# A change to a kernel

A Trainium2 kernel in raw Bass. Each change is traced through the code before it is run; then its result is given, and at the end why.

## The inputs

The reference program's inputs, by name, type and shape:

~~~text
L0_attn_x: float32 [4, 1024, 128]
L0_attn_ln_gamma: float32 [128]
L0_attn_ln_beta: float32 [128]
L0_attn_w_qkv: float32 [128, 3072]
L0_attn_w_out: float32 [1024, 128]
L0_attn_b_out: float32 [128]
L0_ffn_w_gate: float32 [352, 128]
L0_ffn_w_up: float32 [352, 128]
L0_ffn_w_down: float32 [128, 352]
~~~

## The kernel

This version passes the check below. Parts that the changes do not touch are left out, as marked.

~~~python
import itertools
from contextlib import ExitStack
import numpy as np
import concourse.bass as bass
from concourse import mybir
F32 = mybir.dt.float32
F32R = mybir.dt.float32r
I32 = mybir.dt.int32
ALU = mybir.AluOpType
ACT = mybir.ActivationFunctionType
AX = mybir.AxisListType
PART = 128
BATCH, TOKENS, D = 4, 1024, 128
HEADS, HD = 16, 64
INNER = HEADS * HD
FFN = 352
BLOCK = 16
EPS = 1e-5
SCALE = HD ** -0.5
TILES = BATCH * TOKENS // PART
TPB = TOKENS // PART
PPB = HEADS // 2
PAIRS = BATCH * PPB
JT = TOKENS // PART
CH = 512
RING = 8
STEPS = 2 * JT
HALF = TPB // 2
SETS = 3
FIRST_KEYS = 2
QUARTER = CH // 2
KSL = [(0, 128), (128, 128), (256, FFN - 256)]
GT = 4
GROUPS = TILES // GT
ROUND_C = 1.5 * 2.0 ** 22
TIES_DOWN = 1.0 - 2.0 ** -22
EXPONENT = 0x7F800000
RSQRT_SEED = 0x5F3759DF
# ... lines 39 to 41 left out
def each(scale, blocks):
    return scale[:, 0:blocks].unsqueeze(2).broadcast_to([PART, blocks, BLOCK])
def block_program(nc, ctx, x_d, gamma_d, beta_d, wqkv_d, wout_d, bout_d, wg_d, wu_d, wd_d,
                  cos_d, sin_d, ident_d, sums_d, recips_d, out_d):
    def sb(name, shape, dt=F32):
        return ctx.enter_context(nc.sbuf_tensor(name, shape, dt))
    def sem(name):
        return ctx.enter_context(nc.semaphore(name))
    resid = sb("resid", [PART, TILES, D])
# ... lines 51 to 57 left out
    bout = sb("bout", [PART, D])
    wqkv = sb("wqkv", [PART, 2, 3, PART])
    wout = sb("wout", [PART, D])
    kq = sb("kq", [PART, 4, TOKENS])
    raw, swp = [kq[:, 1], kq[:, 3]], [kq[:, 0], kq[:, 2]]
    sin_part = sb("sin_part", [PART, 2, TOKENS])
    heads = sb("heads", [PART, SETS, 2, 2, TOKENS], F32R)
    max_rows = sb("max_rows", [PART, TOKENS], F32R)
    one_rows = sb("one_rows", [PART, PART], F32R)
    mask = sb("mask", [PART, HALF])
    v = sb("v", [PART, 2, JT, PART])
    negmax = sb("negmax", [PART, 2, 2, HALF, 2])
    maxcol = sb("maxcol", [PART, 2, PART])
    probs = sb("probs", [PART, RING, 2, CH])
    first_sum = sb("first_sum", [PART, 2, 2, CH])
    psum_keys = sb("psum_keys", [PART, 2, 2, CH])
    sums = sb("sums_kept", [PART, 2, QUARTER])
    oT = sb("oT", [PART, 2, TOKENS])
# ... lines 76 to 82 stand in the diff
    qrecip = sb("qrecip", [PART, 96])
    qscale = sb("qscale", [PART, 96])
    wgT = sb("wgT", [PART, FFN])
    wuT = sb("wuT", [PART, FFN])
    wdT = sb("wdT", [PART, 3, D])
# ... lines 88 to 95 stand in the diff
    yT = xnT
    y_exp = xn[:, :, :].rearrange("p (g t) d -> p g (t d)", g=2)
    y_val = [xnT[:, g * CH:(g + 1) * CH] for g in range(GROUPS)]
    tanh_all, h_all = ([probs_flat[:, (2 * i + q) * GT * FFN:(2 * i + q + 1) * GT * FFN] for q in range(2)]
                    for i in range(2))
    hT = probs_flat[:, 4 * GT * FFN:4 * GT * FFN + GT * 3 * PART]
    h_exp = [t[:, :].rearrange("p c a n -> p (c a n)")[:, 0:GT * FFN] for t in (psum_keys, first_sum)]
    st = [ctx.enter_context(nc.psum_tensor(f"st{i}", [PART, 2, CH], F32)) for i in range(2)]
    mx = ctx.enter_context(nc.psum_tensor("mx", [PART, 2, CH], F32))
    ms = ctx.enter_context(nc.psum_tensor("ms", [PART, CH], F32))
    po = ctx.enter_context(nc.psum_tensor("po", [PART, CH], F32))
    halves = [st[0][:, c] for c in range(2)]
    gate_up, hT_banks = [mx, st[1]], [ms, po]
    ln_in, tables_in, bout_in = sem("ln_in"), sem("tables_in"), sem("bout_in")
    x_in, ffw_in = [sem(f"x{b}_in") for b in range(BATCH)], sem("ffw_in")
    step = sem("step")
    const_done, one_rows_done = sem("const_done"), sem("one_rows_done")
    bias_added = sem("bias_added")
    xn_done, xnT_ps, xnT_done = sem("xn_done"), sem("xnT_ps"), sem("xnT_done")
    wq_done, wT_ps, wT_done = sem("wq_done"), sem("wT_ps"), sem("wT_done")
    pair_in, wout_in = [sem("even_pair_in"), sem("odd_pair_in")], sem("wout_in")
    mx_full, mx_free, ms_full, ms_free = (sem(n) for n in ("mx_full", "mx_free", "ms_full", "ms_free"))
    po_copied = sem("po_copied")
    cos_done, swap_in = sem("cos_done"), [sem("swap_k_in"), sem("swap_q_in")]
    rotated, hi_done, lo_done = sem("rotated"), sem("hi_done"), sem("lo_done")
    mask_done, key_part = sem("mask_done"), sem("key_part")
    maxcol_done = sem("maxcol_done")
# ... lines 123 to 128 stand in the diff
    h_val_done, hq_done, hT_ps, hT_done = sem("h_val_done"), sem("hq_done"), sem("hT_ps"), sem("hT_done")
    down_ps, y_done, stored, pool_step = sem("down_ps"), sem("y_done"), sem("stored"), sem("pool_step")
    UNITS = (
        (("K", 0),), (("K", 1), ("S", 1)), (("K", 2), ("B", 1)), (("K", 3),),
        (("V", 0),), (("V", 1), ("S", 0)), (("O", 0), ("B", 0)), (("O", 1),))
    def target(P, kind, u):
        return P + {"K": 2, "V": 1, "O": -1, "B": int(u == 0), "S": -u}[kind]
# ... lines 136 to 138 left out
    FIRST, LAST_P = -2, PAIRS
    def batch_unit(P, d):
        if P % PPB == 5 and P < PAIRS - PPB and d in (3, 4):
            return [("X", P // PPB + 1, d - 3)]
        if P % PPB == 4 and PPB < P < PAIRS and d in (3, 4):
            return [("Y", 2 * (P // PPB - 1) + d - 3, 0)]
        return []
    def units_at(P, d):
        return [(kind, target(P, kind, u), u) for kind, u in UNITS[d]
                if 0 <= target(P, kind, u) < PAIRS] + batch_unit(P, d)
    order = [unit for P in range(FIRST, LAST_P + 1) for d in range(JT) for unit in units_at(P, d)]
    order += [("Y", GROUPS - 2, 0), ("Y", GROUPS - 1, 0)]
    order_of = {unit: n for n, unit in enumerate(order)}
    def filled(engine, unit):
        engine.wait_ge(ms_full, order_of[unit] + 1)
    def read_out(engine, unit):
# ... lines 155 to 160 stand in the diff
            if P in after:
                after[P]()
    def over_groups(group, after={}):
        for g in range(GROUPS):
            group(g, g % 2)
            if g in after:
                after[g]()
    def present(P):
        return 0 <= P < PAIRS
    block = ctx.enter_context(nc.Block())
    @block.sync
    def _(sp):
        def load_x(b):
            sp.dma_start(resid[:, b * TPB:(b + 1) * TPB, :], x_d[b].rearrange("(t p) d -> p t d", p=PART))\
              .then_inc(x_in[b], 16)
# ... lines 176 to 184 left out
        sp.dma_start(w_raw[:, 6 * D:6 * D + FFN], wd_d).then_inc(ffw_in, 16)
        def load_pair(X):
# ... lines 187 to 190 left out
            sp.dma_start(wqkv[:, X % 2, :, :],
                         wqkv_d.rearrange("d (s c) -> d s c", s=3)[:, :, w_at:w_at + PART])\
              .then_inc(pair_in[X % 2], 16)
# ... lines 194 to 209 left out
        def return_reciprocals(F, c):
# ... lines 211 to 215 left out
            for a in range(2):
                sp.dma_start(rsum[HD * a:HD * a + HD, bass.ts(c, CH)],
                             recips_d[c, a * CH:(a + 1) * CH].partition_broadcast(HD)).then_inc(recips_in, 16)
        def pair(P):
            F, L = P - 1, P + 2
# ... lines 221 to 242 left out
        for g in range(GROUPS):
            sp.wait_ge(y_done, g + 1)
            sp.dma_start(out_d[g * GT:(g + 1) * GT, :, :].rearrange("t p d -> p t d"),
                         resid[:, g * GT:(g + 1) * GT, :]).then_inc(stored, 16)
        sp.wait_ge(stored, 16 * GROUPS)
    @block.gpsimd
    def _(pool):
# ... lines 250 to 254 left out
        for a in range(2):
            nc.gpsimd.memset(one_rows[HD * a:HD * a + HALF, :].bitcast(F32), 1.0).then_inc(one_rows_done, 1)
        pool.wait_ge(one_rows_done, 2)
        def add_step(P, i):
# ... lines 259 to 261 left out
            wait(pool, exp_done, STEPS * P + i + 1)
            if jt == FIRST_KEYS + 1:
                if P > 0:
                    filled(pool, ("S", P - 1, c))
                first = probs[:, (STEPS * P + i - 1) % RING]
            else:
                pool.wait_ge(key_sum, keys_added(P, c) + jt - FIRST_KEYS - 1)
# ... lines 269 to 293 stand in the diff
            t = resid[:, b * TPB:(b + 1) * TPB, :]
            nc.gpsimd.tensor_tensor(t, t, bout[:, :].unsqueeze(1).broadcast_to([PART, TPB, D]), ALU.add)\
              .then_inc(bias_added, 1)
        def normalise(F, c):
            pool.wait_ge(recips_in, 32 * (2 * F + c) + 32)
            pool.wait_ge(po_copied, 2 * F + c + 1)
            t = oT[:, F % 2, bass.ts(c, CH)]
            nc.gpsimd.tensor_tensor(t, t, rsum[:, bass.ts(c, CH)], ALU.mult).then_inc(norm_done, 1)
        def rope_add(L, s):
            pool.wait_ge(cos_done, 4 * L + 2 * s + 2)
            pool.wait_ge(swap_in[s], 64 * L + 64)
            nc.gpsimd.tensor_tensor(raw[s], raw[s], swp[s], ALU.add).then_inc(rotated, 1)
        def rope_lo(L, s):
            pool.wait_ge(hi_done, 2 * L + s + 1)
            nc.gpsimd.tensor_tensor(heads[:, L % SETS, s, 1], raw[s], heads[:, L % SETS, s, 0].bitcast(F32), ALU.subtract)\
              .then_inc(lo_done, 1)
        def pair(P):
            F, N, L = P - 1, P + 1, P + 2
            b = (P + 3) // PPB
            for i in range(STEPS):
                if i == 0 and b < BATCH and P == max(PPB * b - 3, 0):
# ... lines 315 to 324 stand in the diff
                    rope_add(L, 0)
                if i == 9 and present(F):
                    normalise(F, 1)
                if i == 11 and present(L):
                    rope_add(L, 1)
                if i == 12 and present(L):
                    rope_lo(L, 0)
                if present(P):
                    add_step(P, i)
        round_weights()
        over_pairs(pair)
# ... lines 336 to 342 stand in the diff
        for c in range(2):
            act.wait_ge(xnT_ps, c + 1)
            nc.scalar.activation(xnT[:, bass.ts(c, CH)], halves[c], ACT.Identity, bias=beta[:, 0:1],
                                 scale=gamma[:, 0:1]).then_inc(xnT_done, 1)
        def ffn_weights():
            for m, wT in enumerate((wgT, wuT)):
                act.wait_ge(wT_ps, m + 1)
                nc.scalar.activation(wT[:, :], st[1][:, m, 0:FFN], ACT.Copy).then_inc(wT_done, 1)
            act.wait_ge(wT_ps, 3)
            nc.scalar.activation(wdT[:, 0:2, :].rearrange("p c d -> p (c d)"), halves[0][:, 0:2 * D], ACT.Copy)\
# ... lines 353 to 358 stand in the diff
                                 bias=beta[:, 0:1], scale=gamma[:, 0:1]).then_inc(ms_free, 1)
        def y_evac(g):
            filled(act, ("Y", g, 0))
            nc.scalar.activation(yT[:, g * CH:(g + 1) * CH], ms[:, :], ACT.Copy).then_inc(ms_free, 1)
        def exp(P, i):
            step_n = STEPS * P + i
            act.wait_ge(st_ps, step_n + 1)
# ... lines 366 to 372 left out
            nc.scalar.activation(probs[:, step_n % RING], st[step_n % 2][:, :], ACT.Exp, scale=SCALE)\
              .then_inc(exp_done, 1)
        def v_evac(N, u):
            filled(act, ("V", N, u))
# ... lines 377 to 383 left out
        def po_copy(F, c):
# ... lines 385 to 387 left out
            nc.scalar.activation(oT[:, F % 2, bass.ts(c, CH)], po[:, :], ACT.Copy).then_inc(po_copied, 1)
# ... lines 389 to 392 left out
        def pair(P):
            F, L = P - 1, P + 2
            for d in range(JT):
# ... lines 396 to 398 left out
                if d == 5 and present(L):
# ... lines 400 to 402 left out
                if d == 7 and present(L):
                    hi(L, 1)
                for kind, X, u in units_at(P, d):
                    if kind == "V":
                        v_evac(X, u)
                if d == 0 and present(F):
                    po_copy(F, 1)
                if d == 4 and present(P):
                    po_copy(P, 0)
                for kind, X, u in units_at(P, d):
                    if kind == "S":
                        sum_copy(X, u)
                    if kind == "X":
# ... lines 416 to 421 stand in the diff
                wait(act, gu_ps, GT * g + t + 1)
                nc.scalar.activation(tanh_all[q][:, t * FFN:(t + 1) * FFN], gate_up[t % 2][:, 0, 0:FFN], ACT.Tanh,
                                     scale=0.5).then_inc(tanh_done, 1)
        def copy_hT(g):
            kn = KSL[2][1]
            for t in range(GT):
                wait(act, hT_ps, GT * g + t + 1)
                at = t * 3 * PART
                nc.scalar.activation(hT[:, at:at + 2 * PART], hT_banks[t % 2][:, 0:2 * PART], ACT.Copy)
                nc.scalar.activation(hT[0:kn, at + 2 * PART:at + 3 * PART], hT_banks[t % 2][0:kn, 2 * PART:3 * PART],
                                     ACT.Copy).then_inc(hT_done, 1)
        def group(g, q):
            gate_tanh(g, q, (2, 3))
            if g < GROUPS - 1:
                gate_tanh(g + 1, 1 - q, (0, 1))
# ... lines 437 to 443 stand in the diff
        chain = [0]
        def link(ins):
            ins.then_inc(step, 1)
            chain[0] += 1
            dve.wait_ge(step, chain[0])
        def rsqrt(y, t, a):
            link(nc.vector.tensor_scalar(y.bitcast(I32), t.bitcast(I32), 1, None, ALU.logical_shift_right))
            link(nc.vector.tensor_scalar(y.bitcast(I32), y.bitcast(I32), -1.0, float(RSQRT_SEED),
                                         ALU.mult, ALU.add))
            for _ in range(3):
# ... lines 454 to 463 stand in the diff
            mean, var, tmp0, tmp1, tmp2, rstd = columns(b)
            me, se, mo, so = (ln_stats[:, b * TPB:(b + 1) * TPB, i] for i in (1, 2, 4, 5))
            dve.wait_ge(step, chain[0])
            link(nc.vector.tensor_tensor(mean, me, mo, ALU.add))
            link(nc.vector.tensor_scalar(mean, mean, 0.5, None, ALU.mult))
            link(nc.vector.tensor_tensor(tmp0, me, mo, ALU.subtract))
            link(nc.vector.scalar_tensor_tensor(tmp0, tmp0, 0.25, tmp0, ALU.mult, ALU.mult))
            link(nc.vector.tensor_tensor(var, se, so, ALU.add))
            link(nc.vector.scalar_tensor_tensor(var, var, 1.0 / D, tmp0, ALU.mult, ALU.add))
            link(nc.vector.tensor_scalar(tmp0, var, EPS, None, ALU.add))
        def first_root(b):
            mean, var, tmp0, tmp1, tmp2, rstd = columns(b)
            rsqrt(rstd, tmp0, tmp1)
        def second_root(b):
            mean, var, tmp0, tmp1, tmp2, rstd = columns(b)
            link(nc.vector.tensor_tensor(tmp1, rstd, rstd, ALU.mult))
            link(nc.vector.tensor_tensor(tmp0, tmp1, var, ALU.mult))
            link(nc.vector.tensor_scalar(tmp0, tmp0, EPS, None, ALU.add))
            rsqrt(tmp2, tmp0, tmp1)
            link(nc.vector.tensor_tensor(rstd, rstd, tmp2, ALU.mult))
        def blocked(y):
            return y.rearrange("p (b k) -> p b k", k=BLOCK)
        def block_scales(x, scale, blocks):
            am, sc, rs = (b[:, 0:blocks] for b in (amax, scale, qrecip))
            link(nc.vector.tensor_reduce(am, blocked(x), AX.X, ALU.max, apply_absolute_value=True))
            link(nc.vector.tensor_scalar(sc, am, 1.0 / 6.0, 1e-12, ALU.mult, ALU.max))
            link(nc.vector.reciprocal(rs, sc))
            link(nc.vector.tensor_scalar(rs, rs, TIES_DOWN, None, ALU.mult))
        def scaled(x, val, blocks):
            return nc.vector.tensor_tensor(blocked(val), blocked(x), each(qrecip, blocks), ALU.mult)
        def exponents(val, exp):
            return nc.vector.tensor_scalar(exp.bitcast(I32), val.bitcast(I32), EXPONENT, None, ALU.bitwise_and)
        def round_and_scale(val, exp, scale, blocks):
            link(nc.vector.tensor_tensor(val, val, exp, ALU.add))
            link(nc.vector.tensor_tensor(val, val, exp, ALU.subtract))
            return nc.vector.tensor_tensor(blocked(val), blocked(val), each(scale, blocks),
# ... lines 500 to 521 stand in the diff
        def quantise_weights():
            dve.wait_ge(ffw_in, 16 * 7)
            block_scales(w_raw[:, 0:W_COLS], qscale, W_COLS // BLOCK)
            link(scaled(w_raw[:, 0:W_COLS], w_quant[:, 0:W_COLS], W_COLS // BLOCK))
            link(exponents(w_quant[:, 0:W_COLS], w_work[:, 0:W_COLS]))
            rounding_constants(w_work[:, 0:W_COLS]).then_inc(w_val_done, 1)
        def row_maxima(N, u):
# ... lines 529 to 531 left out
            nc.vector.tensor_reduce(negmax[:, t // HALF, :, t % HALF, half], banks[:, :], AX.X, ALU.max, negate=True)\
              .then_inc(mx_free, 1)
        def max_columns(N, c):
            dve.wait_ge(mx_free, 16 * N + 8 * c + 8)
            nc.vector.tensor_reduce(maxcol[:, c].rearrange("p (a k) -> p a k", a=2)[:, :, 0:HALF], negmax[:, c], AX.X,
                                    ALU.min).then_inc(maxcol_done, 1)
        def spread_maxima(N, c):
# ... lines 539 to 542 left out
            nc.vector.tensor_tensor(max_rows[:, bass.ts(c, CH)].rearrange("p (t q) -> p t q", t=HALF),
                                    ms[:, 0:PART].unsqueeze(1).broadcast_to(tiles),
                                    mask[:, :].unsqueeze(2).broadcast_to(tiles), ALU.mult).then_inc(ms_free, 1)
        def first_keys(P, c, a):
# ... lines 547 to 549 left out
            nc.vector.tensor_reduce(first_sum[:, c, a], probs[:, 0:FIRST_KEYS, a].rearrange("p r n -> p n r"), AX.X,
                                    ALU.add).then_inc(key_part, 1)
        def rope_parts(L, u):
# ... lines 553 to 558 left out
            nc.vector.tensor_tensor(raw[s][:, part], ms[:, :], cos[:, part], ALU.mult).then_inc(cos_done, 1)
            nc.vector.tensor_tensor(sin_part[:, s, part], ms[:, :], sin[:, part], ALU.mult).then_inc(ms_free, 1)
        def reciprocals(F, c):
            dve.wait_ge(sums_in, 16 * (2 * F + c) + 16)
            nc.vector.reciprocal(spread[:, c, :], spread[:, c, :]).then_inc(recip_done, 1)
        def accumulate(F, u):
# ... lines 565 to 567 left out
            if F % PPB == 0:
                dve.wait_ge(bias_added, F // PPB + 1)
            first = (F // PPB) * TPB + HALF * u
            t = resid[:, first:first + HALF, :].rearrange("p t d -> p (t d)")
            nc.vector.tensor_tensor(t, ms[:, :], t, ALU.add).then_inc(ms_free, 1)
        def pair(P):
            F = P - 1
            for d in range(JT):
# ... lines 576 to 581 left out
                for kind, X, u in units_at(P, d):
                    if kind == "K":
                        rope_parts(X, u)
                    if kind == "B":
                        spread_maxima(X, u)
                    if kind == "O" and present(P):
                        accumulate(X, u)
                if present(P) and d in (1, 3, 5, 6):
                    first_keys(P, d // HALF, int(d in (3, 6)))
                if d == 3 and present(F) and present(P):
                    reciprocals(F, 1)
                if d == 7 and present(P):
                    reciprocals(P, 0)
                if present(P):
# ... lines 596 to 669 stand in the diff
        dve.wait_ge(key_sum, keys_added(PAIRS, 0))
        dve.wait_ge(pv_ps, STEPS * PAIRS)
        def gated(g, q):
            wait(dve, hT_ps, GT * (g - 1))
            for t in range(GT):
                e, h = tanh_all[q][:, t * FFN:(t + 1) * FFN], h_all[q][:, t * FFN:(t + 1) * FFN]
                gate, up = gate_up[t % 2][:, 0], gate_up[t % 2][:, 1]
                if t == 2 and g > 1:
                    add_residual(g - 2, q)
                wait(dve, tanh_done, GT * g + t + 1)
                link(nc.vector.scalar_tensor_tensor(h, e, 1.0, gate[:, 0:FFN], ALU.add, ALU.mult))
                nc.vector.scalar_tensor_tensor(h, h, 0.5, up[:, 0:FFN], ALU.mult, ALU.mult).then_inc(h_done, 1)
# ... lines 682 to 687 stand in the diff
            block_scales(h_all[q], h_scale[:, q], GT * FFN // BLOCK)
            link(scaled(h_all[q], h_all[q], GT * FFN // BLOCK))
            link(exponents(h_all[q], h_exp[q]))
            if g < GROUPS - 1:
                rounding_constants(h_exp[q]).then_inc(h_val_done, 1)
            else:
                link(rounding_constants(h_exp[q]))
                round_and_scale(h_all[q], h_exp[q], h_scale[:, q], GT * FFN // BLOCK).then_inc(h_own_done, 1)
        def add_residual(g, q):
            wait(dve, down_ps, g + 1)
# ... lines 698 to 705 stand in the diff
    def _(pe):
        mm = nc.tensor.matmul
        pe.wait_ge(ln_in, 48)
        pe.wait_ge(const_done, 1)
        pe.wait_ge(one_rows_done, 2)
        for c in range(2):
            pe.wait_ge(xn_done, HALF * c + HALF)
            for t in range(HALF):
                last = nc.tensor.transpose(halves[c][:, bass.ts(t, PART)], xn[:, HALF * c + t, :], ident[:, :])
            last.then_inc(xnT_ps, 1)
        def ffn_weights():
            pe.wait_ge(wq_done, 1)
            pe.wait_ge(xnT_done, 2)
            for m in range(2):
                for c, (k0, kn) in enumerate(KSL):
                    last = nc.tensor.transpose(st[1][:, m, k0:k0 + kn], w_quant[0:kn, (3 * m + c) * D:(3 * m + c + 1) * D],
                                               ident[0:kn, 0:kn])
                last.then_inc(wT_ps, 1)
            for c, (k0, kn) in enumerate(KSL):
                last = nc.tensor.transpose(halves[0][0:kn, c * D:(c + 1) * D], w_quant[:, 6 * D + k0:6 * D + k0 + kn],
                                           ident[:, :])
            last.then_inc(wT_ps, 1)
        def bank(unit):
            wait(pe, ms_free, order_of[unit])
        def scores(P, i):
# ... lines 731 to 742 left out
            for n, (stationary, moving) in enumerate(terms):
                for a in range(2):
                    rows = slice(HD * a, HD * a + HD)
                    last = mm(st[step_n % 2][:, a], stationary[rows], moving[rows], start=(n == 0), stop=(n == 3))
            last.then_inc(st_ps, 1)
        def times_v(step_n):
# ... lines 749 to 755 left out
            for a in range(2):
                last = mm(po[HD * a:HD * a + HD, :], v[:, P % 2, jt, HD * a:HD * a + HD],
                          probs[:, step_n % RING, a], start=(jt == 0), stop=(jt == JT - 1))
            last.then_inc(pv_ps, 1)
        def batch(X):
            return xnT[:, (X // PPB) * TOKENS:(X // PPB + 1) * TOKENS]
        def project_v(N, u):
            bank(("V", N, u))
            pe.wait_ge(pair_in[N % 2], 16 * (N // 2 + 1))
            for t in range(HALF):
                last = mm(ms[:, bass.ts(t, PART)], batch(N)[:, bass.ts(HALF * u + t, PART)], wqkv[:, N % 2, 2, :],
                          start=True, stop=True)
            last.then_inc(ms_full, 1)
# ... lines 769 to 778 left out
        def max_scores(N, u):
# ... lines 780 to 790 left out
            for a in range(2):
                rows = slice(HD * a, HD * a + HD)
                last = mm(banks[:, a, :], heads[rows, N % SETS, 1, 0, bass.ts(t, PART)],
                          heads[rows, N % SETS, 0, 0, bass.ts(half, CH)], start=True, stop=True)
            last.then_inc(mx_full, 1)
# ... lines 796 to 799 left out
        def softmax_sums(F, c):
# ... lines 801 to 803 left out
            for part in (first_sum, psum_keys):
                for j in range(4):
                    a, quarter = j // 2, bass.ts(j % 2, QUARTER)
                    last = mm(ms[32 * j:32 * j + 32, 0:QUARTER], ones[:, 0:32], part[:, c, a, quarter],
                              start=part is first_sum, stop=part is psum_keys)
            last.then_inc(ms_full, 1)
        def output_projection(F, u):
# ... lines 811 to 813 left out
            for t in range(HALF):
                last = mm(ms[:, bass.ts(t, D)], oT[:, F % 2, bass.ts(HALF * u + t, PART)], wout[:, :],
                          start=True, stop=True)
            last.then_inc(ms_full, 1)
# ... lines 818 to 847 left out
        def transpose_xn(b, c):
            bank(("X", b, c))
            pe.wait_ge(xn_done, TPB * b + HALF * c + HALF)
            for t in range(HALF):
                last = nc.tensor.transpose(ms[:, bass.ts(t, PART)], xn[:, HALF * c + t, :], ident[:, :])
            last.then_inc(ms_full, 1)
        def transpose_y(g):
            bank(("Y", g, 0))
            pe.wait_ge(yq_done, g + 1)
            for t in range(GT):
                last = nc.tensor.transpose(ms[:, bass.ts(t, PART)], y_val[g][:, bass.ts(t, D)], ident[:, :])
            last.then_inc(ms_full, 1)
        over_pairs(pair, {-2: ffn_weights})
        pe.wait_ge(mx_free, 16 * PAIRS)
        pe.wait_ge(po_copied, 2 * PAIRS)
        def gate_and_up(g, q, tiles):
            read_out(pe, ("Y", g, 0))
            for t in tiles:
                wait(pe, h_done, GT * g + t - 1)
                for half, wT in ((0, wgT), (1, wuT)):
                    last = mm(gate_up[t % 2][:, half, 0:FFN], yT[:, g * CH + t * PART:g * CH + (t + 1) * PART], wT[:, :],
                              start=True, stop=True)
                last.then_inc(gu_ps, 1)
        def transpose_h(g, q, t):
            wait(pe, hT_done, GT * g + t - 1)
            for c, (k0, kn) in enumerate(KSL):
                last = nc.tensor.transpose(hT_banks[t % 2][0:kn, c * PART:(c + 1) * PART],
                                           h_all[q][:, t * FFN + k0:t * FFN + k0 + kn], ident[:, :])
            last.then_inc(hT_ps, 1)
        def down(g, q):
            if g == GROUPS - 1:
                pe.wait_ge(h_own_done, 1)
            else:
                wait(pe, hq_done, g + 1)
            transpose_h(g, q, 0)
            transpose_h(g, q, 1)
            for t in range(GT):
                wait(pe, hT_done, GT * g + t + 1)
                for c, (k0, kn) in enumerate(KSL):
                    at = (3 * t + c) * PART
                    last = mm(halves[q][:, t * D:(t + 1) * D], hT[0:kn, at:at + PART], wdT[0:kn, c, :],
                              start=(c == 0), stop=(c == 2))
                if t + 2 < GT:
                    transpose_h(g, q, t + 2)
            last.then_inc(down_ps, 1)
        def group(g, q):
            gate_and_up(g, q, (2, 3))
            if g < GROUPS - 1:
                gate_and_up(g + 1, 1 - q, (0, 1))
            if g > 0:
                down(g - 1, 1 - q)
        def last_output():
            for u in range(2):
                output_projection(PAIRS - 1, u)
            read_out(pe, ("O", PAIRS - 1, 1))
        def last_y(g):
# ... lines 904 to 910 stand in the diff
def rope_tables():
    inv = (1.0 / np.float32(10000.0) ** (np.arange(0, HD, 2, dtype=np.float32) / np.float32(HD))).astype(np.float32)
    ang = np.arange(TOKENS, dtype=np.float32)[None, :] * inv[:, None]
    c, s = np.cos(ang).astype(np.float32), np.sin(ang).astype(np.float32)
    return np.concatenate([c, c, c, c]), np.concatenate([s, -s, s, -s])
def kernel(**inputs):
    import numpy as _np
# ... lines 918 to 937 left out
~~~

## The check

Each version is built for the chip and then run in the instruction-level simulator with its race detector on. The run must end, and the outputs must be finite and agree with the reference within bounds. A version can fail by a data race, a semaphore race, a deadlock, NaN or inf, wrong values, a read of memory that it has not written, or a refusal by the build. The simulator fills memory that was never written with NaN and refuses most reads of bytes that still belong to an earlier tile.

## Change 1, to the kernel above

~~~diff
--- before.py
+++ after.py
@@ -76,7 +76,8 @@
     rsum = sb("rsum", [PART, TOKENS])
     spread = sb("spread", [PART, 2, TOKENS // PART])
     xn = sb("xn", [PART, TPB, D])
-    ln_columns = sb("ln_columns", [PART, 12 * TILES])
+    ln_columns = sb("ln_columns", [PART, 13 * TILES])
+    y_recip = sb("y_recip", [PART, 2, CH // BLOCK])
     y_scale = sb("y_scale", [PART, 2, CH // BLOCK])
     h_scale = sb("h_scale", [PART, 2, GT * FFN // BLOCK])
     amax = sb("amax", [PART, 96])
@@ -88,8 +89,8 @@
     flat = "p a n -> p (a n)"
     probs_flat = probs[:, :].rearrange("p r a n -> p (r a n)")
     ln_stats = ln_columns[:, 0:6 * TILES].rearrange("p (t s) -> p t s", s=6)
-    ln_mean, ln_var, ln_tmp0, ln_tmp1, ln_tmp2, ln_rstd = (ln_columns[:, (6 + i) * TILES:(7 + i) * TILES]
-                                                           for i in range(6))
+    ln_mean, ln_var, ln_tmp0, ln_tmp1, ln_tmp2, ln_rstd, ln_shift = (
+        ln_columns[:, (6 + i) * TILES:(7 + i) * TILES] for i in range(7))
     W_COLS = 6 * D + FFN
     w_raw, w_quant = probs_flat[:, 0:2 * TOKENS], probs_flat[:, 2 * TOKENS:4 * TOKENS]
     w_work = psum_keys[:, :].rearrange("p c a n -> p (c a n)")
@@ -123,6 +124,9 @@
     st_ps, exp_done, pv_ps, key_sum = sem("st_ps"), sem("exp_done"), sem("pv_ps"), sem("key_sum")
     recip_done, norm_done = sem("recip_done"), sem("norm_done")
     sums_out, sums_in, recips_out, recips_in = (sem(n) for n in ("sums_out", "sums_in", "recips_out", "recips_in"))
+    stats_done, roots_begun, seeds_done, rstd_done = (sem(n) for n in ("stats_done", "roots_begun", "seeds_done",
+                                                                       "rstd_done"))
+    y_normalised, y_recip_done, y_scaled = sem("y_normalised"), sem("y_recip_done"), sem("y_scaled")
     w_val_done, y_val_done, yq_done = sem("w_val_done"), sem("y_val_done"), sem("yq_done")
     h_own_done = sem("h_own_done")
     gu_ps, tanh_done, h_done = sem("gu_ps"), sem("tanh_done"), sem("h_done")
@@ -155,6 +159,9 @@
         engine.wait_ge(ms_free, order_of[unit] + 1)
     def keys_added(P, c):
         return (JT - FIRST_KEYS - 1) * (2 * P + c)
+    ATTENTION_ROWS = slice(TPB, TILES)
+    def batch_rows(b):
+        return slice(b * TPB, (b + 1) * TPB)
     def over_pairs(pair, after={}):
         for P in range(FIRST, LAST_P + 1):
             pair(P)
@@ -269,25 +276,89 @@
                 first = psum_keys[:, c]
             nc.gpsimd.tensor_tensor(psum_keys[:, c], first, probs[:, (STEPS * P + i) % RING], ALU.add)\
               .then_inc(key_sum, 1)
-        def round_and_scale(val, exp, scale, blocks, step):
+        chain = [0]
+        def link(ins):
+            ins.then_inc(pool_step, 1)
+            chain[0] += 1
+            pool.wait_ge(pool_step, chain[0])
+        def round_and_scale(val, exp, scale, blocks):
             b3 = val.rearrange("p (b k) -> p b k", k=BLOCK)
-            nc.gpsimd.tensor_tensor(val, val, exp, ALU.add).then_inc(pool_step, 1)
-            pool.wait_ge(pool_step, step + 1)
-            nc.gpsimd.tensor_tensor(val, val, exp, ALU.subtract).then_inc(pool_step, 1)
-            pool.wait_ge(pool_step, step + 2)
+            link(nc.gpsimd.tensor_tensor(val, val, exp, ALU.add))
+            link(nc.gpsimd.tensor_tensor(val, val, exp, ALU.subtract))
             return nc.gpsimd.tensor_tensor(b3, b3, each(scale, blocks),
                                            ALU.mult)
-        rounds = itertools.count(0, 2)
         def round_weights():
             pool.wait_ge(w_val_done, 1)
-            round_and_scale(w_quant[:, 0:W_COLS], w_work[:, 0:W_COLS], qscale, W_COLS // BLOCK, next(rounds))\
-                .then_inc(wq_done, 1)
+            round_and_scale(w_quant[:, 0:W_COLS], w_work[:, 0:W_COLS], qscale, W_COLS // BLOCK).then_inc(wq_done, 1)
+        def scale_y(g):
+            pool.wait_ge(y_recip_done, g + 1)
+            y = y_val[g].rearrange("p (b k) -> p b k", k=BLOCK)
+            nc.gpsimd.tensor_tensor(y, y, each(y_recip[:, g % 2], CH // BLOCK), ALU.mult).then_inc(y_scaled, 1)
         def round_y(g):
             pool.wait_ge(y_val_done, g + 1)
-            round_and_scale(y_val[g], y_exp[:, g % 2], y_scale[:, g % 2], CH // BLOCK, next(rounds)).then_inc(yq_done, 1)
+            round_and_scale(y_val[g], y_exp[:, g % 2], y_scale[:, g % 2], CH // BLOCK).then_inc(yq_done, 1)
         def round_h(g, q):
             pool.wait_ge(h_val_done, g + 1)
-            round_and_scale(h_all[q], h_exp[q], h_scale[:, q], GT * FFN // BLOCK, next(rounds)).then_inc(hq_done, 1)
+            round_and_scale(h_all[q], h_exp[q], h_scale[:, q], GT * FFN // BLOCK).then_inc(hq_done, 1)
+        def variance(rows, statistics, root):
+            pool.wait_ge(stats_done, statistics)
+            mean, var, tmp0, tmp1 = (m[:, rows] for m in (ln_mean, ln_var, ln_tmp0, ln_tmp1))
+            me, se, mo, so = (ln_stats[:, rows, i] for i in (1, 2, 4, 5))
+            link(nc.gpsimd.tensor_tensor(mean, me, mo, ALU.add))
+            link(nc.gpsimd.tensor_scalar(mean, mean, 0.5, None, ALU.mult))
+            link(nc.gpsimd.tensor_tensor(tmp0, me, mo, ALU.subtract))
+            link(nc.gpsimd.tensor_tensor(tmp0, tmp0, tmp0, ALU.mult))
+            link(nc.gpsimd.tensor_scalar(tmp0, tmp0, 0.25, None, ALU.mult))
+            link(nc.gpsimd.tensor_tensor(var, se, so, ALU.add))
+            link(nc.gpsimd.tensor_scalar(var, var, 1.0 / D, None, ALU.mult))
+            link(nc.gpsimd.tensor_tensor(var, var, tmp0, ALU.add))
+            nc.gpsimd.tensor_scalar(tmp0, var, EPS, None, ALU.add).then_inc(roots_begun, 1)
+            pool.wait_ge(roots_begun, root)
+        def newton(y, rows, root):
+            t, a = ln_tmp0[:, rows], ln_tmp1[:, rows]
+            pool.wait_ge(seeds_done, root)
+            for _ in range(3):
+                link(nc.gpsimd.tensor_tensor(a, y, y, ALU.mult))
+                link(nc.gpsimd.tensor_tensor(a, a, t, ALU.mult))
+                link(nc.gpsimd.tensor_scalar(a, a, -0.5, 1.5, ALU.mult, ALU.add))
+                link(nc.gpsimd.tensor_tensor(y, y, a, ALU.mult))
+        def twice(rows, root):
+            tmp0, tmp1 = ln_tmp0[:, rows], ln_tmp1[:, rows]
+            newton(ln_rstd[:, rows], rows, root - 1)
+            link(nc.gpsimd.tensor_tensor(tmp1, ln_rstd[:, rows], ln_rstd[:, rows], ALU.mult))
+            link(nc.gpsimd.tensor_tensor(tmp0, tmp1, ln_var[:, rows], ALU.mult))
+            nc.gpsimd.tensor_scalar(tmp0, tmp0, EPS, None, ALU.add).then_inc(roots_begun, 1)
+            pool.wait_ge(roots_begun, root)
+        def shift(rows):
+            link(nc.gpsimd.tensor_tensor(ln_shift[:, rows], ln_mean[:, rows], ln_rstd[:, rows], ALU.mult))
+            nc.gpsimd.tensor_scalar(ln_shift[:, rows], ln_shift[:, rows], -1.0, None, ALU.mult).then_inc(rstd_done, 1)
+        def attention_norm(P, i):
+            rows = ATTENTION_ROWS
+            if (P, i) == (1, 6):
+                variance(rows, BATCH - 1, 1)
+            if (P, i) == (1, 14):
+                twice(rows, 2)
+            if (P, i) == (2, 14):
+                newton(ln_tmp2[:, rows], rows, 2)
+                link(nc.gpsimd.tensor_tensor(ln_rstd[:, rows], ln_rstd[:, rows], ln_tmp2[:, rows], ALU.mult))
+                shift(rows)
+        def ffn_norm(P, i):
+            b = P // PPB - 1
+            if b < 0:
+                return
+            if (P % PPB, i) == (1, 6):
+                variance(batch_rows(b), BATCH + b, b + 3)
+            if (P % PPB, i) == (1, 14):
+                newton(ln_rstd[:, batch_rows(b)], batch_rows(b), b + 3)
+                shift(batch_rows(b))
+            if (P % PPB, i) == (2, 12):
+                scale_y(2 * b)
+            if (P % PPB, i) == (3, 2):
+                scale_y(2 * b + 1)
+            if (P % PPB, i) == (3, 5):
+                round_y(2 * b)
+            if (P % PPB, i) == (3, 12):
+                round_y(2 * b + 1)
         def add_bias(b):
             pool.wait_ge(bout_in, 16)
             pool.wait_ge(xn_done, TPB * (b + 1))
@@ -315,10 +386,9 @@
                     add_bias(b)
                 if i == 1 and present(N):
                     rope_lo(N, 1)
-                if i == 8 and P % PPB == 3 and P > PPB:
-                    round_y(2 * (P // PPB) - 1)
-                if i == 14 and P % PPB == 2 and P > PPB:
-                    round_y(2 * (P // PPB) - 2)
+                if present(P):
+                    attention_norm(P, i)
+                    ffn_norm(P, i)
                 if i == 2 and present(F):
                     normalise(F, 0)
                 if i == 7 and present(L):
@@ -336,7 +406,18 @@
         def group(g, q):
             if g < GROUPS - 1:
                 round_h(g, q)
-        over_groups(group, {2: lambda: round_y(GROUPS - 2), 3: lambda: round_y(GROUPS - 1)})
+        def last_variance():
+            variance(batch_rows(BATCH - 1), 2 * BATCH - 1, BATCH + 2)
+        def last_roots():
+            newton(ln_rstd[:, batch_rows(BATCH - 1)], batch_rows(BATCH - 1), BATCH + 2)
+            shift(batch_rows(BATCH - 1))
+        def last_scaled():
+            scale_y(GROUPS - 2)
+            scale_y(GROUPS - 1)
+        def last_rounded():
+            round_y(GROUPS - 2)
+            round_y(GROUPS - 1)
+        over_groups(group, {0: last_variance, 1: last_roots, 2: last_scaled, 3: last_rounded})
     @block.scalar
     def _(act):
         act.wait_ge(ln_in, 48)
@@ -353,6 +434,25 @@
               .then_inc(wT_done, 1)
             kn = KSL[2][1]
             nc.scalar.activation(wdT[0:kn, 2, :], halves[0][0:kn, 2 * D:3 * D], ACT.Copy).then_inc(wT_done, 1)
+        def normalise_x(b, c):
+            act.wait_ge(rstd_done, 1)
+            if b > 1:
+                filled(act, ("X", b - 1, 1))
+                act.wait_ge(yq_done, 2 * b - 2)
+            else:
+                act.wait_ge(xnT_ps, 2)
+            for t in range(HALF * c, HALF * c + HALF):
+                j = b * TPB + t
+                nc.scalar.activation(xn[:, t, :], resid[:, j, :], ACT.Identity, bias=ln_shift[:, j:j + 1],
+                                     scale=ln_rstd[:, j:j + 1]).then_inc(xn_done, 1)
+        def normalise_y(g):
+            b = g // 2
+            act.wait_ge(rstd_done, b + 2)
+            filled(act, ("V", PPB * b + PPB - 1, 1))
+            for t in range(GT):
+                j = g * GT + t
+                nc.scalar.activation(y_val[g][:, t * D:(t + 1) * D], resid[:, j, :], ACT.Identity,
+                                     bias=ln_shift[:, j:j + 1], scale=ln_rstd[:, j:j + 1]).then_inc(y_normalised, 1)
         def x_evac(b, c):
             filled(act, ("X", b, c))
             nc.scalar.activation(xnT[:, b * TOKENS + c * CH:b * TOKENS + (c + 1) * CH], ms[:, :], ACT.Identity,
@@ -416,6 +516,10 @@
                         x_evac(X, u)
                     if kind == "Y":
                         y_evac(X)
+                if P % PPB == 4 and P < PAIRS - PPB and d in (0, 2):
+                    normalise_x(P // PPB + 1, d // 2)
+                if P % PPB == 2 and PPB < P < PAIRS and d in (0, 2):
+                    normalise_y(2 * (P // PPB - 1) + d // 2)
         over_pairs(pair)
         def gate_tanh(g, q, tiles):
             for t in tiles:
@@ -437,7 +541,10 @@
             if g > 0:
                 copy_hT(g - 1)
         gate_tanh(0, 0, (0, 1))
-        over_groups(group, {3: lambda: y_evac(GROUPS - 2), 4: lambda: y_evac(GROUPS - 1)})
+        def last_normalised():
+            normalise_y(GROUPS - 2)
+            normalise_y(GROUPS - 1)
+        over_groups(group, {2: last_normalised, 4: lambda: y_evac(GROUPS - 2), 5: lambda: y_evac(GROUPS - 1)})
         copy_hT(GROUPS - 1)
     @block.vector
     def _(dve):
@@ -454,10 +561,13 @@
                 link(nc.vector.scalar_tensor_tensor(a, y, -0.5, y, ALU.mult, ALU.mult))
                 link(nc.vector.tensor_tensor(a, a, t, ALU.mult))
                 link(nc.vector.scalar_tensor_tensor(y, a, 1.5, y, ALU.add, ALU.mult))
-        def tile_statistics(b):
+        def tile_statistics(b, done):
             for t in range(b * TPB, (b + 1) * TPB):
-                nc.vector.bn_stats(ln_stats[:, t, :], resid[:, t, :]).then_inc(step, 1)
-            chain[0] += TPB
+                last = nc.vector.bn_stats(ln_stats[:, t, :], resid[:, t, :])
+                if t % TPB < TPB - 1:
+                    last.then_inc(step, 1)
+            last.then_inc(done, 1)
+            chain[0] += TPB - 1
         def columns(b):
             return (m[:, b * TPB:(b + 1) * TPB] for m in (ln_mean, ln_var, ln_tmp0, ln_tmp1, ln_tmp2, ln_rstd))
         def variance(b):
@@ -500,22 +610,17 @@
                                            ALU.mult)
         def rounding_constants(exp):
             return nc.vector.tensor_scalar(exp, exp, 1.0, ROUND_C, ALU.max, ALU.mult)
-        def normalise_x(b):
-            if b > 1:
-                filled(dve, ("X", b - 1, 1))
-                dve.wait_ge(yq_done, 2 * b - 2)
-            elif b == 1:
-                dve.wait_ge(xnT_ps, 2)
+        def normalise_first():
             for t in range(TPB):
-                j = b * TPB + t
-                nc.vector.tensor_scalar(xn[:, t, :], resid[:, j, :], ln_mean[:, j:j + 1], ln_rstd[:, j:j + 1],
+                nc.vector.tensor_scalar(xn[:, t, :], resid[:, t, :], ln_mean[:, t:t + 1], ln_rstd[:, t:t + 1],
                                         ALU.subtract, ALU.mult).then_inc(xn_done, 1)
         dve.wait_ge(x_in[0], 16)
-        tile_statistics(0)
+        tile_statistics(0, step)
+        chain[0] += 1
         variance(0)
         first_root(0)
         second_root(0)
-        normalise_x(0)
+        normalise_first()
         dve.wait_ge(ln_in, 48)
         nc.vector.tensor_tensor(mask[:, :], ident[:, 0:HALF], ident[:, HD:HD + HALF], ALU.add).then_inc(mask_done, 1)
         dve.wait_ge(mask_done, 1)
@@ -596,74 +701,61 @@
                     next_batch(P, d)
                     finished_batch(P, d)
         def next_batch(P, d):
-            b = (P + 5) // PPB
-            if b >= BATCH:
-                return
-            if P % PPB == 3:
-                if d == 4:
-                    dve.wait_ge(x_in[b], 16)
-                    tile_statistics(b)
-                if d == 5:
-                    variance(b)
-                if d == 7:
-                    first_root(b)
-            if P % PPB == 4:
-                if d == 4:
-                    second_root(b)
-                if d == 7:
-                    normalise_x(b)
+            if (P, d) in ((0, 5), (0, 7), (1, 0)):
+                b = ((0, 5), (0, 7), (1, 0)).index((P, d)) + 1
+                dve.wait_ge(x_in[b], 16)
+                tile_statistics(b, stats_done)
+                dve.wait_ge(step, chain[0])
+            if (P, d) == (1, 5):
+                seed(ln_rstd, ATTENTION_ROWS, 1)
+            if (P, d) == (2, 5):
+                seed(ln_tmp2, ATTENTION_ROWS, 2)
         def finished_batch(P, d):
             b = P // PPB - 1
             if b < 0:
                 return
-            if P % PPB == 1:
-                if d == 0:
-                    read_out(dve, ("O", PPB * b + PPB - 1, 1))
-                    tile_statistics(b)
-                if d == 4:
-                    variance(b)
-                    first_root(b)
-                if d == 7:
-                    normalise_y(2 * b)
-            if P % PPB == 2:
-                if d == 0:
-                    scale_y(2 * b)
-                if d == 4:
-                    exponents_y(2 * b)
-                    normalise_y(2 * b + 1)
-                if d == 5:
-                    scale_y(2 * b + 1)
-                if d == 7:
-                    exponents_y(2 * b + 1)
-        def normalise_y(g):
-            filled(dve, ("V", PPB * (g // 2) + PPB - 1, 1))
-            for t in range(GT):
-                j = g * GT + t
-                nc.vector.tensor_scalar(y_val[g][:, t * D:(t + 1) * D], resid[:, j, :], ln_mean[:, j:j + 1],
-                                        ln_rstd[:, j:j + 1], ALU.subtract, ALU.mult).then_inc(step, 1)
-            chain[0] += GT
-        def scale_y(g):
+            if (P % PPB, d) == (1, 0):
+                read_out(dve, ("O", PPB * b + PPB - 1, 1))
+                tile_statistics(b, stats_done)
+                dve.wait_ge(step, chain[0])
+            if (P % PPB, d) == (1, 5):
+                seed(ln_rstd, batch_rows(b), b + 3)
+            if (P % PPB, d) in ((2, 4), (2, 7)):
+                reciprocals_y(2 * b + int(d == 7))
+            if (P % PPB, d) in ((3, 0), (3, 4)):
+                exponents_y(2 * b + int(d == 4))
+        def seed(y, rows, root):
+            dve.wait_ge(roots_begun, root)
+            y, t = y[:, rows].bitcast(I32), ln_tmp0[:, rows].bitcast(I32)
+            link(nc.vector.tensor_scalar(y, t, 1, None, ALU.logical_shift_right))
+            nc.vector.tensor_scalar(y, y, -1.0, float(RSQRT_SEED), ALU.mult, ALU.add).then_inc(seeds_done, 1)
+        def reciprocals_y(g):
+            dve.wait_ge(y_normalised, GT * (g + 1))
             if g >= 2:
                 dve.wait_ge(yq_done, g - 1)
-            dve.wait_ge(step, chain[0])
-            block_scales(y_val[g], y_scale[:, g % 2], CH // BLOCK)
-            link(scaled(y_val[g], y_val[g], CH // BLOCK))
+            am, sc, rs = amax[:, 0:CH // BLOCK], y_scale[:, g % 2], y_recip[:, g % 2]
+            link(nc.vector.tensor_reduce(am, blocked(y_val[g]), AX.X, ALU.max, apply_absolute_value=True))
+            link(nc.vector.tensor_scalar(sc, am, 1.0 / 6.0, 1e-12, ALU.mult, ALU.max))
+            link(nc.vector.reciprocal(rs, sc))
+            nc.vector.tensor_scalar(rs, rs, TIES_DOWN, None, ALU.mult).then_inc(y_recip_done, 1)
         def exponents_y(g):
+            dve.wait_ge(y_scaled, g + 1)
             if g // 2 + 1 < BATCH:
                 filled(dve, ("X", g // 2 + 1, 1))
             link(exponents(y_val[g], y_exp[:, g % 2]))
             rounding_constants(y_exp[:, g % 2]).then_inc(y_val_done, 1)
-        def last_batch_statistics():
+        def last_statistics():
             for u in range(2):
                 accumulate(PAIRS - 1, u)
             read_out(dve, ("O", PAIRS - 1, 1))
-            tile_statistics(BATCH - 1)
-            variance(BATCH - 1)
-            first_root(BATCH - 1)
-        def last_batch_y(g):
-            normalise_y(g)
-            scale_y(g)
-            exponents_y(g)
+            tile_statistics(BATCH - 1, stats_done)
+            dve.wait_ge(step, chain[0])
+        def last_reciprocals():
+            reciprocals_y(GROUPS - 2)
+            reciprocals_y(GROUPS - 1)
+        def last_exponents():
+            exponents_y(GROUPS - 2)
+            exponents_y(GROUPS - 1)
         quantise_weights()
         over_pairs(pair)
         dve.wait_ge(exp_done, STEPS * PAIRS)
@@ -682,6 +774,14 @@
             if g == 0:
                 reciprocals(PAIRS - 1, 1)
                 filled(dve, ("S", PAIRS - 1, 1))
+            if g == 1:
+                last_statistics()
+            if g == 2:
+                seed(ln_rstd, batch_rows(BATCH - 1), BATCH + 2)
+            if g == 3:
+                last_reciprocals()
+            if g == 4:
+                last_exponents()
             wait(dve, h_done, GT * g + GT)
             if g > 1:
                 dve.wait_ge(hq_done, g - 1)
@@ -698,8 +798,7 @@
             t = resid[:, g * GT:(g + 1) * GT, :]
             nc.vector.tensor_tensor(t, halves[q].rearrange("p (t d) -> p t d", t=GT), t, ALU.add)\
               .then_inc(y_done, 1)
-        over_groups(gated, {1: last_batch_statistics, 2: lambda: last_batch_y(GROUPS - 2),
-                            3: lambda: last_batch_y(GROUPS - 1)})
+        over_groups(gated)
         add_residual(GROUPS - 2, 0)
         add_residual(GROUPS - 1, 1)
     @block.tensor
@@ -904,7 +1003,7 @@
             transpose_y(g)
             read_out(pe, ("Y", g, 0))
         gate_and_up(0, 0, (0, 1))
-        over_groups(group, {1: last_output, 3: lambda: last_y(GROUPS - 2), 4: lambda: last_y(GROUPS - 1)})
+        over_groups(group, {0: last_output, 4: lambda: last_y(GROUPS - 2), 5: lambda: last_y(GROUPS - 1)})
         down(GROUPS - 1, 1)
 _INS = ['L0_attn_x', 'L0_attn_ln_gamma', 'L0_attn_ln_beta', 'L0_attn_w_qkv', 'L0_attn_w_out',
         'L0_attn_b_out', 'L0_ffn_w_gate', 'L0_ffn_w_up', 'L0_ffn_w_down']
~~~

### Trace

1. Hunks, in order.
- Buffers: `ln_columns` 12 to 13 blocks of 32 columns; new `y_recip`; new view `ln_shift`.
- Semaphores: seven new ones, `stats_done`, `roots_begun`, `seeds_done`, `rstd_done`, `y_normalised`, `y_recip_done`, `y_scaled`.
- Helpers `ATTENTION_ROWS` (8 to 31) and `batch_rows`.
- Pool: own `chain`; `scale_y`, `variance`, `newton`, `twice`, `shift`, scheduled by `attention_norm` and `ffn_norm`; tail callbacks after groups 0, 1, 2, 3.
- Scalar: `normalise_x`, `normalise_y` on `xn`, `y_val`; tail callbacks after 2, 4, 5.
- Vector: `tile_statistics(b, done)`, `normalise_first`, `seed`, `reciprocals_y`, `exponents_y`; tail work moves inside `gated` at g = 1, 2, 3, 4.
- Tensor: `last_output` moves from after group 1 to after group 0; `last_y` from after 3, 4 to after 4, 5. Bank `ms`.

2. Space. `ln_shift` ends at column 13*32 = 416, exactly the new width. Growth is 128 + 256 = 384 bytes per partition. The printed tensors sum to 184208 bytes. The left-out ones should include `xnT` (16384), `cos` and `sin` (8192), `ident` (512) and `ones`, bringing it near 209800 of the about 212,800 usable. About 3 KB would stay free, though the hidden lines keep this an estimate.

3. Counts of `stats_done`. Attention batches 1, 2, 3 give 1, 2, 3; `variance(rows, BATCH - 1, 1)` waits for 3. Finished batches 0, 1, 2 give 4, 5, 6, and `BATCH + b` asks 4, 5, 6. The tail asks `2 * BATCH - 1` = 7. `roots_begun`: 1 and 2 for attention, then `b + 3` = 3, 4, 5, and `BATCH + 2` = 6. `seeds_done` follows the same numbers. `rstd_done`: 1, then `b + 2`. All agree.

4. Does `stats_done` on the last `bn_stats` cover the seven before it? VectorE is a strict FIFO, so yes; `rope_parts` likewise signals `ms_free` only from its second read of `ms`. The first call adds 7 and then 1 to `chain`, 8 in all, matching eight `step` increments.

5. Attention schedule. Vector (P=1, d=0) finishes statistics; Pool (1,6) does the variance; Vector (1,5) seeds, having already passed `first_keys` for d = 5, so Pool is not starved of exps. Pool (1,14) waits for seed 1, raises `roots_begun` to 2; Vector (2,5) seeds `ln_tmp2`; Pool (2,14) ends with `rstd_done` 1. Scalar needs it at P=4. Whether the x batches are loaded by P=0 depends on left-out sync lines, so nothing is concluded there.

6. Can `xn` be overwritten early? For b=1 scalar waits for `xnT_ps` 2; for b=2, `filled(act, ("X", 1, 1))` and `yq_done` 2, reached at Pool (11,12), before scalar P=12. For b=3 it is `yq_done` 4 at Pool (19,12), before P=20. Increments of `xn_done` change from Vector to Scalar only after PE has seen 8, so no wait has two possible sources. `add_bias(1)` at P=5 waits for `xn_done` 16, so `resid` is read before it changes.

7. FFN middle trip, b=0. Vector (9,0) statistics, Pool (9,6), Vector (9,5), Pool (9,14), Scalar (10,0) and (10,2), Vector (10,4) and (10,7), Pool (10,12) and (11,2), Vector (11,0) and (11,4), Pool (11,5) and (11,12), PE at P=12. Each wait points to an earlier place. Reuse of `y_recip[:, g % 2]` is closed by `dve.wait_ge(yq_done, g - 1)`.

8. Arithmetic. `me-mo` squared times 0.25, plus `(se+so)/D`, equals the old variance. Newton's `y*(1.5-0.5*y*y*t)` is the old step. `x*rstd + (-mean*rstd)` matches up to rounding. The operands on Pool are all SBUF, which avoids its lack of a PSUM port (the Trainium skill's PSUM page).

9. Tail: does the moved `last_output` still meet its reader? PE `group(0)` runs `gate_and_up(0, 0, (2, 3))` and `gate_and_up(1, 1, (0, 1))`, so `gu_ps` is 2 + 2 + 2 = 6. Then, by `{0: last_output, ...}`, PE runs the two output projections of pair 31 and `read_out(pe, ("O", PAIRS - 1, 1))`.
That wait needs `ms_free` at the order of O(31,1) plus one. The increments for O(31,0) and O(31,1) come from `accumulate(PAIRS - 1, u)`. In `pair` that call requires `present(P)`, false at P=32, leaving only `last_statistics`.

10. Where does Vector reach `last_statistics`? It is in `gated` under `if g == 1:`, after the `for t in range(GT)` loop, at the indentation of the `if g == 0:` block. Vector g=0 needs `tanh_done` 1 to 4, available, and `reciprocals(31, 1)` runs, so the PE's normalised input can arrive. Vector g=1: t=0 and t=1 wait for `tanh_done` 5 and 6, available. At t=2, `wait(dve, tanh_done, GT * g + t + 1)` asks for 7.
Scalar raises `tanh_done` to 7 in its `group(1)`, `gate_tanh(1, 1, (2, 3))`, after `gu_ps` 7. PE makes `gu_ps` 7 in its `group(1)`, after `last_output`.

11. Could another increment let PE through? Each unit frees `ms` once. The remaining scalar ones, `y_evac(6)` and `y_evac(7)`, come after groups 4 and 5. Pool makes no `ms_free`. So PE waits for Vector's accumulate, Vector waits for Scalar's tanh 7, Scalar waits for PE's matmul 7. Before the change, PE ran `group(1)` first, raising `gu_ps` to 10, and the cycle was absent. PE actually stops one unit earlier: `bank(unit)` for O(31,1), if called by `output_projection` as in its siblings, already needs O(31,0) freed. The printed `read_out` suffices alone.

12. Remaining tail places. `last_y(6)` after group 4 precedes the use in group 5 (`gate_and_up(6, ..., (0, 1))`), and `last_y(7)` after group 5 precedes group 6. These are consistent but lie beyond the stop.

13. Weighing. The fused normalisation rounding and the hidden load order are only possible concerns. The cycle PE, Vector, Scalar over `ms_free`, `tanh_done` and `gu_ps` is present on every schedule, so the forecast is a hang at the start of FFN group 1.

Verdict before the run: it deadlocks (chance of passing: 3 in 100).

### Result

The version deadlocked.

~~~text
DeadlockException: Deadlock detected!
simulate(): machine quiescent with 30 timeline(s) still parked — deadlock:
  core 0 I-1184: parked on SemWait { wait: SyncWait { sync_type: semaphore, id: 164, ant_name: Some("y_done"), wait_mode: sem_ge_imm, wait_value: Some(1), wait_reg: None }, receive_overhead_ns: 0 }
  core 0 I-19529: parked on SemWait { wait: SyncWait { sync_type: semaphore, id: 124, ant_name: Some("ms_free"), wait_mode: sem_ge_imm, wait_value: Some(395), wait_reg: None }, receive_overhead_ns: 12 }
  core 0 I-2974: parked on SemWait { wait: SyncWait { sync_type: semaphore, id: 145, ant_name: Some("stats_done"), wait_mode: sem_ge_imm, wait_value: Some(7), wait_reg: None }, receive_overhead_ns: 35 }
  core 0 I-5983: parked on SemWait { wait: SyncWait { sync_type: semaphore, id: 156, ant_name: Some("gu_ps"), wait_mode: sem_ge_imm, wait_value: Some(7), wait_reg: None }, receive_overhead_ns: 8 }
[cut]
~~~

## Trying a fix

Steps 9 to 11 found this cycle. The message shows PE at `ms_free` 395, the `bank` wait of O(31,1), Scalar at `gu_ps` 7, Pool at `stats_done` 7 and SP at `y_done` 1; Vector's line is in the cut. `last_output` must follow PE's `group(1)`.

~~~diff
--- before.py
+++ after.py
@@ -1004,5 +1004,5 @@
             read_out(pe, ("Y", g, 0))
         gate_and_up(0, 0, (0, 1))
-        over_groups(group, {0: last_output, 4: lambda: last_y(GROUPS - 2), 5: lambda: last_y(GROUPS - 1)})
+        over_groups(group, {1: last_output, 4: lambda: last_y(GROUPS - 2), 5: lambda: last_y(GROUPS - 1)})
         down(GROUPS - 1, 1)
 _INS = ['L0_attn_x', 'L0_attn_ln_gamma', 'L0_attn_ln_beta', 'L0_attn_w_qkv', 'L0_attn_w_out',
~~~

PE first raises `gu_ps` to 8, so Vector ends its g = 1 loop and reaches `accumulate`. `down(0, 0)` needs only `hq_done` 1 and scalar copies, both available. The later `roots_begun` 6, `rstd_done` 5 and `y_recip_done` 8 waits also point backwards. The `ms` reuse follows `hT_done` 4, as in the passing kernel. A race that the hang hid, perhaps over `stats_done` or in left-out lines, is the remaining risk. Chance of passing: 87 in 100.

The patched version passed the check.

The run confirms the repaired tail wait order and shows no hidden second fault; the patched version was not run on a chip. The patch cures the cycle and gives up only the earlier place of `last_output`. "`last_output` must follow PE's `group(1)`" is too strong: its first `gate_and_up` would be enough, or `last_statistics()` could move under `if g == 0:`, untested. Naming the `bank` wait rested on left-out lines, so it is likely.

## Why change 1 failed

The rule is the code's own wait order on in-order queues: work that feeds a wait on another engine must not sit behind a wait whose release depends on work that the other engine has queued after its own wait. Before the change, key 1 on TensorE and `1: last_batch_statistics` on VectorE placed both sides after their group 1, so the gate and up matmuls came first. A chip would hang too, since these are real semaphore waits; not run.

The trace in hindsight. The trace's forecast was right. Steps 9 to 11 decided it: the sole source of the `ms_free` increments for O(31,0) and O(31,1), `gu_ps` at 6, and VectorE's need for `tanh_done` 7.

Step 11 left open whether `output_projection` calls `bank(unit)`, since that line is left out; the awaited 395, not 396, makes that likely. Step 2's total near 209800 rested on left-out tensors, and step 5 left the x loads open. The patched version keeps both, so neither fails this check. Step 13's rounding concern also passes there.

To carry over. When a callback's key in a per-group table is changed on one engine, find the program place of the only increments it waits for on the other engine, then check whether that place needs work queued behind the callback.
